# A change to a kernel

A Trainium2 kernel in raw Bass. Each change is traced through the code before it is run; then its result is given, and at the end why.

## The inputs

From the reference program:

~~~python
kernel_name = 'mk_gps_d2_gnn_r32_1842f0'
~~~

The reference program's inputs, by name, type and shape:

~~~text
x: float32 [625, 1024]
src: int32 [10625]
dst: int32 [10625]
edge_weight: float32 [10625]
L0_gnn_W: float32 [1024, 1024]
L0_mix_gamma1: float32 [1024]
L0_mix_beta1: float32 [1024]
L0_mix_wq: float32 [1024, 16, 64]
L0_mix_wk: float32 [1024, 16, 64]
L0_mix_wv: float32 [1024, 16, 64]
L0_mix_wo: float32 [16, 64, 1024]
L0_mix_w1: float32 [1024, 128]
L0_mix_b1: float32 [128]
L0_mix_w2: float32 [128, 1024]
L0_mix_b2: float32 [1024]
L0_ffn_gate_w: float32 [1024, 8]
L0_ffn_gate_up_w: float32 [8, 1024, 128]
L0_ffn_down_w: float32 [8, 64, 1024]
L1_gnn_rms_w: float32 [1024]
L1_gnn_W_down: float32 [1024, 256]
L1_gnn_Wl: float32 [256, 256]
L1_gnn_Wr: float32 [256, 256]
L1_gnn_att: float32 [4, 64]
L1_gnn_W_up: float32 [256, 1024]
L1_mix_Wq: float32 [1024, 1024]
L1_mix_Wk: float32 [1024, 1024]
L1_mix_Wv: float32 [1024, 1024]
L1_mix_Wo: float32 [1024, 1024]
L1_mix_bo: float32 [1024]
L1_mix_proj: float32 [266, 64]
L1_ffn_gate_w: float32 [16, 1024]
L1_ffn_We1: float32 [16, 511, 1024]
L1_ffn_be1: float32 [16, 511]
L1_ffn_We3: float32 [16, 511, 1024]
L1_ffn_be3: float32 [16, 511]
L1_ffn_We2: float32 [16, 1023, 512]
L1_ffn_be2: float32 [16, 1023]
L1_ffn_Ws1: float32 [1023, 1024]
L1_ffn_bs1: float32 [1023]
L1_ffn_Ws3: float32 [1023, 1024]
L1_ffn_bs3: float32 [1023]
L1_ffn_Ws2: float32 [1023, 1024]
L1_ffn_bs2: float32 [1023]
~~~

## The kernel

This version passes the check below. Parts that the changes do not touch are left out, as marked.

~~~python
from contextlib import ExitStack
import concourse.bass as bass
from concourse import mybir
F32 = mybir.dt.float32
BF16 = mybir.dt.bfloat16
F32R = mybir.dt.float32r
F16 = mybir.dt.float16
I32 = mybir.dt.int32
ACT = mybir.ActivationFunctionType
ALU = mybir.AluOpType
AX = mybir.AxisListType
P = 128
N = 625
T = 5
R = N // T
# ... lines 16 to 19 left out
EB = 85
EDGES = EB * R
M = 266
GH, GD = 4, 64
HID = GH * GD
# ... lines 25 to 28 left out
NBLK = (2 * N + NE1 * (BLK - 1)) // BLK
# ... lines 30 to 35 left out
        self.sem, self.n = sem, 0
    def mark(self, ins, by=1):
        ins.then_inc(self.sem, by)
        self.n += by
        return self.n
# ... lines 41 to 74 left out
    def issue(self, sp, until=None):
# ... lines 76 to 92 left out
def tok(t):
    return slice(t * R, (t + 1) * R)
def gps_kernel(nc, a, out):
    ctx = ExitStack()
    with ctx:
        def sem(name):
            return ctx.enter_context(nc.semaphore(name))
# ... lines 100 to 105 left out
        TABLE_ROWS = P * 3072
        tables_d = [dram(f"table{i}_d", (TABLE_ROWS, 2)) for i in range(2)]
        pairs_d = dram("pairs_d", (N, 2 * N))
        pid_d = dram("pid_d", (1, EDGES))
        xl_d = dram("xl_d", (N, HID))
        xr_d = dram("xr_d", (N, HID))
        score_d = dram("score_d", (TABLE_ROWS, GH))
        xn3_d = dram("xn3_d", (N, D))
        token_d = dram("token_d", (AHEAD * BLK, 2), I32)
        routed_d = dram("routed_d", (2 * N + AHEAD * BLK, D))
# ... lines 116 to 127 left out
        d_filled, d_emptied = sem("d_filled"), sem("d_emptied")
# ... lines 129 to 157 left out
        def after(eng, steps):
            eng.wait_ge(steps.sem, steps.n)
# ... lines 160 to 201 left out
        def pe_keep_busy(pe, n):
            sring.wait_empty(pe)
            for _ in range(n):
                pe.matmul(banks[7][:, 0:P], ones[:], ones[:], start=True, stop=True)
        def pe_transposes(pe, src, chunks=K):
            for k in range(chunks):
                ring = (dring, sring)[k % 2]
                bank = ring.produce(pe)
                for t in range(4):
                    ins = pe.transpose(bank[:, tok(t)], src[:, t, k * P:(k + 1) * P], ident[0:R, 0:R])
                ins.then_inc(ring.filled, 1)
            for g in range(chunks // 4):
                ring = (dring, sring)[g % 2]
                bank = ring.produce(pe)
                for j in range(4):
                    k = 4 * g + j
                    ins = pe.transpose(bank[:, tok(j)], src[:, 4, k * P:(k + 1) * P], ident[0:R, 0:R])
                ins.then_inc(ring.filled, 1)
        def evac_transposes(eng, ring, parity, dst, put, chunks=K, scaled=False):
# ... lines 221 to 223 left out
            for g in range(parity, chunks // 4, 2):
                bank = ring.consume(eng)
                if not scaled:
                    put(dst[:, 4 * g:4 * g + 4, 4 * R:N],
                        bank[:, 0:4 * R].rearrange("p (k r) -> p k r", k=4), 4 * g)\
                        .then_inc(ring.emptied, 1)
                else:
                    for j in range(4):
                        ins = put(dst[:, 4 * g + j, 4 * R:N], bank[:, tok(j)], 4 * g + j)
# ... lines 233 to 236 left out
        def pe_gemm_rows(pe, act_t, halves=2, chunks=K, beside=None):
            for h in range(halves):
                w = wt.take(pe)
                for t in range(T):
                    bank = dring.produce(pe)
                    for k in range(chunks):
                        ins = pe.matmul(bank[0:R, :], act_t[:, k, tok(t)], w[:, k * HALF:(k + 1) * HALF],
# ... lines 244 to 262 left out
        def pe_gemm_slot(pe, act_t, chunks):
            w = wt.take(pe)
            for h in range(2):
                for t in range(T):
                    bank = dring.produce(pe)
                    for k in range(chunks):
                        ins = pe.matmul(bank[0:R, :], act_t[:, k, tok(t)],
# ... lines 270 to 273 left out
        def rows_tiles(v, halves=2):
            for h in range(halves):
                for t in range(T):
                    yield t, slice(h * HALF, (h + 1) * HALF), dring.consume(v)[0:R, :]
        def cols_tiles(eng, halves=2, ring=dring):
            for m in range(4 * halves):
                for at, n in TOKEN_PIECES:
                    yield m, slice(at, at + n), ring.consume(eng)[:, 0:n]
        mid = scope()
        turned_a = sb("turned_a", [P, K, N], scope=mid)
        WIDE = 104
        flat_b = sb("flat_b", [P, T * HEADS * (DH + 1) + WIDE], scope=mid)
        flat_c = sb("flat_c", [P, T * D], scope=mid)
        flat_d = sb("flat_d", [P, T * HEADS * (DH + 1)], scope=mid)
        def as_turned(flat):
            return flat[:, 0:K * N].rearrange("p (k n) -> p k n", n=N)
# ... lines 290 to 294 left out
        CHUNKS, CHUNK = EB // CH_B, CH_B * R
# ... lines 296 to 310 left out
        pid = above(EB)
        pid_move = above(EB)
        edge_sums = above(2 * EB).rearrange("r (b k) -> r b k", k=2)
        edge_at = above(EB).bitcast(I32)
# ... lines 315 to 321 left out
        pairs = lower[0:R, 0:8 * N].rearrange("r (s k c) -> r s k c", s=2, k=2)
        adj_t = lower[0:R, 8 * N:13 * N].rearrange("r (s n) -> r s n", n=N)
# ... lines 324 to 334 left out
        ints, floats = flat_d[:, 0:4 * P].bitcast(I32), flat_d[:, 4 * P:8 * P]
# ... lines 336 to 343 left out
        with nc.Block() as block:
            @block.tensor
            def _(pe):
# ... lines 347 to 370 left out
                for t in range(T):
                    for p0, n in GROUPS:
                        bank = dring.produce(pe)
                        for p in range(p0, p0 + n):
                            ins = pe.matmul(bank[0:R, (p - p0) * PAIR:(p - p0 + 1) * PAIR], q_t[:, p, tok(t)],
# ... lines 376 to 380 left out
                def turn_adjacency(n):
# ... lines 382 to 386 left out
                    for s0, n in ((0, 4), (4, 1)):
                        bank = dring.produce(pe)
                        for j in range(n):
                            ins = pe.transpose(bank[0:R, tok(j)], weights[:, tok(s0 + j)], ident[0:R, 0:R])
                        ins.then_inc(d_filled, 1)
                    pe.wait_ge(d_filled, dring.made)
                    pe.sem_inc(adj_turned, 1)
                pe_gemm_rows(pe, ln1_t, beside=turn_adjacency)
            @block.gpsimd
            def _(pool):
# ... lines 397 to 401 left out
                pool.affine_select(out=ident[:], in_=ident[:], compare_op=ALU.not_equal, fill=1.0, base=0,
                                   pattern=[[-1, P]], channel_multiplier=1).then_inc(consts_made, 1)
                pool.affine_select(out=lower_tri, in_=lower_tri, compare_op=ALU.is_ge, fill=1.0, base=0,
                                   pattern=[[1, R]], channel_multiplier=-1).then_inc(spare_set, 1)
                pool.iota(spare_row.bitcast(I32), [[1, 1]], base=N * N, channel_multiplier=1).then_inc(spare_set, 1)
                pool.wait_ge(tables_clear, 32)
                for b in range(EB):
# ... lines 409 to 417 left out
                    pool.indirect_dma_start(
                        out=tables_d[b % 2], out_offset=bass.IndirectOffsetOnAxis(ap=edge_at[:, b:b + 1], axis=0),
                        in_=edge_sums[:, b, :], in_offset=None, compute_op=ALU.add).then_inc(added[b % 2], 16)
                def load_pairs(t):
                    for k in range(2):
                        pool.dma_start(pairs[:, t % 2, k, :],
                                       tables_d[k][0:N * N, :].rearrange("(d s) k -> d (s k)", s=N)[tok(t), :])\
                            .then_inc(pairs_in[t % 2], 16)
                pool.wait_ge(added[0], 16 * ((EB + 1) // 2))
                pool.wait_ge(added[1], 16 * (EB // 2))
# ... lines 428 to 430 left out
                for t in range(T):
# ... lines 432 to 435 left out
                    pool.dma_start(pairs_d[tok(t), :], pairs[:, t % 2, 0, :]).then_inc(pairs_out, 16)
# ... lines 437 to 440 left out
            def dve_ids(v):
# ... lines 442 to 447 left out
                ids_made.mark(v.tensor_copy(floats[0:EB, 0:2 * P].rearrange(halves, k=2)[:, :, 0:R],
                                            ints[0:EB, 0:2 * P].rearrange(halves, k=2)[:, :, 0:R]))
                step(v.tensor_copy(floats[0:R, 2 * P:].rearrange(halves, k=2)[:, :, 0:EB],
                                   ints[0:R, 2 * P:].rearrange(halves, k=2)[:, :, 0:EB]))
                v.tensor_copy(spare_f, spare_row[0:R, :].bitcast(I32)).then_inc(ids_made.sem, 1)
                ids_made.n += 1
                step(v.scalar_tensor_tensor(out=floats[0:EB, 0:R], in0=floats[0:EB, P:P + R], scalar=float(N),
                                            in1=floats[0:EB, 0:R], op0=ALU.mult, op1=ALU.add))
                step(v.scalar_tensor_tensor(out=pid, in0=floats[0:R, 3 * P:3 * P + EB], scalar=float(N),
                                            in1=floats[0:R, 2 * P:2 * P + EB], op0=ALU.mult, op1=ALU.add))
# ... lines 458 to 484 left out
            def _(v):
# ... lines 486 to 527 left out
                def keep_adjacency(n):
# ... lines 529 to 531 left out
                    v.tensor_copy(adj_t[:, 0:4, tok(t)], dring.consume(v)[0:R, 0:4 * R].rearrange("r (s n) -> r s n", n=R))\
                        .then_inc(d_emptied, 1)
                    v.tensor_copy(adj_t[:, 4, tok(t)], dring.consume(v)[0:R, 0:R]).then_inc(d_emptied, 1)
                dve_add_to_res(v, beside=keep_adjacency)
            @block.scalar
            def _(s):
# ... lines 538 to 545 left out
                s.dma_start(ints[0:EB, 0:R], a["src_rows"]).then_inc(ints_in, 16)
                s.dma_start(ints[0:EB, P:P + R], a["dst_rows"]).then_inc(ints_in, 16)
                s.dma_start(ints[0:R, 2 * P:2 * P + EB], a["src"]).then_inc(ints_in, 16)
                s.dma_start(ints[0:R, 3 * P:3 * P + EB], a["dst"]).then_inc(ints_in, 16)
                s.wait_ge(ids_made.sem, 4)
                s.dma_start(pid_d.rearrange("o (b e) -> (o b) e", e=R), floats[0:EB, 0:R]).then_inc(ids_out, 16)
# ... lines 552 to 564 left out
            def _(sp):
# ... lines 566 to 572 left out
                for table in tables_d:
                    sp.dma_start(table.rearrange("(p n c) k -> p n (c k)", p=P, c=HALF // 2),
# ... lines 575 to 579 left out
        mid_t = eq_buf[:, 0:N]
# ... lines 581 to 590 left out
        tile_order.insert(tile_order.index(("mlp", 2 * T - 1)), ("turn", 0))
        tile_order.append(("turn", 1))
        spare_at = [K * HID + 4 * HID]
# ... lines 594 to 612 left out
        no_edge_set, scores_clear = sem("no_edge_set"), sem("scores_clear")
        HALF_E = NE0 // 2
        gu_marks = {}
        def pe_logits(pe, act_t, gate, ne):
            bank = dring.produce(pe)
            for t in range(T):
                for k in range(K):
                    ins = pe.matmul(bank[0:R, t * GATE_W:(t + 1) * GATE_W], act_t[:, k, tok(t)],
                                    gate[:, k * ne:k * ne + GATE_W], start=(k == 0), stop=(k == K - 1))
            ins.then_inc(d_filled, 1)
        def dve_top2(v, r, ne, call):
# ... lines 624 to 632 left out
            v.sem_inc(router_sem[0], 1)
# ... lines 634 to 658 left out
        down_t = flat_b[:, 0:HID // P * N].rearrange("p (k n) -> p k n", n=N)
        xlr = flat_b[0:R, 2 * N:2 * N + T * 2 * HID].rearrange("r (t c) -> r t c", t=T)
        rms_scaled, xlr_made = sem("rms_scaled"), []
# ... lines 662 to 664 left out
        def pe_turn(pe, src, t, ready):
            pe.wait_ge(normed.sem, ready)
            for g, ring in ((0, dring), (1, sring)):
                bank = ring.produce(pe)
                for j in range(4):
                    ins = pe.transpose(bank[:, tok(j)], src[:, t, (4 * g + j) * P:(4 * g + j + 1) * P], ident[0:R, 0:R])
# ... lines 671 to 674 left out
            pe.wait_ge(s_emptied, mark[1])
        def keep_turned_rows(eng, ring, g, dst, t, copy):
            bank = ring.consume(eng)
            copy(dst[:, 4 * g:4 * g + 4, tok(t)], bank[:, 0:4 * R].rearrange("p (k r) -> p k r", k=4))\
                .then_inc(ring.emptied, 1)
        def dve_tile_var(v, t, eps):
            after(v, dve_step)
            dve_step.mark(v.bn_aggr(mv[:, t, :], stats[:, t, :, :].rearrange("p h s -> p (h s)")))
            after(v, dve_step)
            v.tensor_scalar(var_eps[:, t:t + 1], mv[:, t, 1:2], eps, None, ALU.add).then_inc(ln_var, 1)
            ln_calls[0] += 1
            return ln_calls[0]
        def dve_tile_norm(v, src, dst, t, call):
            v.wait_ge(ln_root, call)
            dve_step.mark(v.reciprocal(rstd[:, t:t + 1], root[:, t:t + 1]))
            after(v, dve_step)
            normed.mark(v.tensor_scalar(dst[:, t, :], src[:, t, :], mv[:, t, 0:1], rstd[:, t:t + 1],
                                        ALU.subtract, ALU.mult))
        def act_tile_root(s, t):
            act_calls[0] += 1
            s.wait_ge(ln_var, act_calls[0])
            s.activation(root[:, t:t + 1], var_eps[:, t:t + 1], ACT.Sqrt).then_inc(ln_root, 1)
# ... lines 697 to 702 stand in the diff
        gat_at = [0]
        def carve(floats, rows=R):
            gat_at[0] += floats
# ... lines 706 to 712 stand in the diff
        lrelu_flat = carve(GB * HID)
        lrelu = lrelu_flat.rearrange("r (b c) -> r b c", b=GB)
        src1_f, dst1_f = lrelu_flat[:, 0:EB], lrelu_flat[:, EB:2 * EB]
        xl_pad = carve(T * GH * P).rearrange("r (s h c) -> r s h c", s=T, h=GH)
        top = carve(T * GH).rearrange("r (t h) -> r t h", h=GH)
        gden = carve(T * GH).rearrange("r (t h) -> r t h", h=GH)
        sq = carve(2 * N, rows=P).rearrange("p (s n) -> p s n", s=2)
        MC = 89
        context = carve(2 * 3 * 2 * (DH + 1), rows=MC).rearrange("p (s c d) -> p s c d", s=2, c=3)
        gathered = [sem("gathered_0"), sem("gathered_1")]
# ... lines 723 to 757 stand in the diff
            after(v, gat_step)
            gat_step.mark(v.tensor_tensor(lrelu, lrelu, att_b.unsqueeze(1).to_broadcast([R, GB, HID]), ALU.mult))
# ... lines 760 to 768 stand in the diff
        neg_q = carve(T * HEADS).rearrange("r (t h) -> r t h", h=HEADS)
        neg_k = carve(T * HEADS).rearrange("r (t h) -> r t h", h=HEADS)
        SEL = 100
        pair_sel = sb("pair_sel", [P, SEL + HEADS - 2], scope=mix)
        kmax = carve(T * HEADS).rearrange("r (t h) -> r t h", h=HEADS)
        assert gat_at[0] <= 3 * 4096
        hmax = sb("hmax", [R, HEADS], scope=mix)
        gmax = sb("gmax", [HEADS, 1], scope=mix)
        gdiag = sb("gdiag", [HEADS, HEADS], scope=mix)
        kf_flat = sb("kf", [R, 2 * M], scope=mix)
        kf = kf_flat[:].rearrange("r (s m) -> r s m", s=2)
        qf_flat = sb("qf", [R, 2 * 3 * MC], scope=mix)
        qf = qf_flat[:].rearrange("r (s m) -> r s m", s=2)
        qf_t = sb("qf_t", [MC, 2, 3, R], scope=mix)
        q_top = sb("q_top", [R, 2, 2], scope=mix)
        row_den = sb("row_den", [R, T], scope=mix)
        eps_ratio = sb("eps_ratio", [P, 1], scope=mix)
        o1 = x_buf[0:R, 0:T * D].rearrange("r (t d) -> r t d", d=D)
        bo = q1_t[0:R, 0:2, 0:HALF]
        scores = ends_flat[:, 0:2 * GH * N].rearrange("r (s n h) -> r s n h", s=2, h=GH)
        counts = [flat[:, 0:2 * N].rearrange("r (n k) -> r n k", k=2) for flat in (lrelu_flat, wring[0:R, 2, 2048:])]
        probs = x_buf[0:R, 0:2 * GH * N].rearrange("r (s h n) -> r s h n", s=2, h=GH)
        probs_t = v1_flat[:, 0:2 * T * GH * R].rearrange("r (s a h d) -> r s a h d", s=2, a=T, h=GH)
        scale_diag = [flat[:, 0:GH * R].rearrange("r (h d) -> r h d", h=GH) for flat in (kf_flat, qf_flat)]
        gat_t = q1_t[:, 6:8, :]
# ... lines 794 to 802 stand in the diff
        CH = ((0, MC), (MC, MC), (2 * MC, M - 2 * MC))
        RATIO, EPS_F = float(M) ** -0.5, 1e-4
        UNITS, Q_LAG = HEADS * T, T
        hs_names = ("k_prod", "k_exp", "k_feat", "k_used", "q_prod", "q_top_made", "q_exp", "q_turned",
                    "q_feat", "q_used", "ctx_copied", "o_copied")
        hsem = {n: sem(n) for n in hs_names}
        score_in = [sem("score_in_0"), sem("score_in_1")]
        count_in = [sem("count_in_0"), sem("count_in_1")]
        TURN_AT = {2: 0, 4: 1, 6: 2, 7: 3, 8: 4}
        ROWS_AT = {4: 0, 6: 1, 7: 2, 8: 3, 9: 4}
        FIND_AT = {2: 2, 4: 3, 6: 4}
        WEIGH_AT = {0: 0, 1: 1, 3: 2, 5: 3, 7: 4}
        tops_made, exps_made, diags_made = sem("tops_made"), sem("exps_made"), sem("diags_made")
        soft = Steps(sem("soft"))
        gat_marks = {}
        with nc.Block() as block:
            @block.tensor
            def _(pe):
                def agg_tile(n):
                    h, t = agg_order[n]
                    bank = dring.produce(pe)
                    for s in range(T):
                        ins = pe.matmul(bank[0:R, :], adj_t[:, s, tok(t)], support[:, s, h * HALF:(h + 1) * HALF],
# ... lines 826 to 841 left out
                for kind, n in tile_order:
# ... lines 843 to 852 left out
                    pe.matmul(bank[0:R, :], mid_t[:, tok(t)], w[:, D + h * HALF:D + (h + 1) * HALF],
# ... lines 854 to 856 left out
                def turn_hidden(t):
                    pe.wait_ge(hidden_done, t + 1)
                    bank = sring.produce(pe)
                    for c in range(4):
                        ins = pe.transpose(bank[:, tok(c)], rows[:, t, c * P:(c + 1) * P], ident[0:R, 0:R])
                    ins.then_inc(s_filled, 1)
                    turned["hidden", t] = sring.made
                for h in range(2):
                    w = wt.take(pe)
                    for t in range(T):
# ... lines 867 to 869 left out
                        for k in range(K):
                            ins = pe.matmul(bank[0:R, :], x_t[:, k, tok(t)], w[:, k * HALF:(k + 1) * HALF],
# ... lines 872 to 888 left out
                for h in range(2):
                    for t in range(T):
# ... lines 891 to 893 left out
                        for k in range(4):
                            ins = pe.matmul(bank[0:R, :], x_t[:, k, tok(t)],
# ... lines 896 to 906 left out
                for n, (at, cols) in enumerate(TOKEN_PIECES):
# ... lines 908 to 910 left out
                    for m in range(2):
                        bank = dring.produce(pe)
                        for k in range(K):
                            ins = pe.matmul(bank[:, 0:cols], w[:, k * HID + m * P:k * HID + (m + 1) * P],
# ... lines 915 to 917 left out
                def ends(h, m):
# ... lines 919 to 921 left out
                    for t in range(T):
                        bank = dring.produce(pe)
                        for side in range(2):
                            for k in range(2):
                                at = K * HID + side * 2 * HID + k * HID
                                ins = pe.matmul(bank[0:R, side * HID:(side + 1) * HID], down_t[:, k, tok(t)],
                                                w[:, at:at + HID], start=(k == 0), stop=(k == 1))
# ... lines 929 to 934 left out
                def key_products(n):
                    pe.wait_ge(s_emptied, keys_made)
                    for u in range(n * KMAX_U, (n + 1) * KMAX_U):
                        h, t, p0 = u // T, u % T, DH * (u // T % 2)
                        bank = dring.produce(pe)
                        pe.matmul(bank[0:R, 0:M], k1_t[p0:p0 + DH, h // 2, tok(t)], proj[p0:p0 + DH, :],
# ... lines 941 to 943 left out
                for side in range(2):
                    bank = dring.produce(pe)
                    for k in range(K):
                        pe.wait_ge(squared.sem, side * K + k + 1)
                        at = HEADS - 2 - 2 * k
                        for t in range(T):
                            ins = pe.matmul(bank[0:R, t * SEL:(t + 1) * SEL], sq[:, k % 2, tok(t)],
# ... lines 951 to 954 left out
                    pe.sem_inc(d_filled, 1)
# ... lines 956 to 963 left out
                for u in range(UNITS + Q_LAG + 3):
                    h, t, p0 = u // T, u % T, DH * (u // T % 2)
                    if u < UNITS:
                        if u >= 1:
                            pe.wait_ge(hsem["k_exp"], u)
                        pe.matmul(banks[0][0:R, 0:M], k1_t[p0:p0 + DH, h // 2, tok(t)], proj[p0:p0 + DH, :],
                                  start=True, stop=True).then_inc(hsem["k_prod"], 1)
                    q = u - Q_LAG
                    if 0 <= q < UNITS:
# ... lines 973 to 975 left out
                        pe.matmul(banks[1 + q % 2][0:R, 0:M], q1_t[p0:p0 + DH, h // 2, tok(t)], proj[p0:p0 + DH, :],
# ... lines 977 to 1018 left out
                def turn_probs(t):
                    pe.wait_ge(diags_made, t + 1)
                    for a in range(T):
                        bank = sring.produce(pe)
                        for h in range(GH):
                            ins = pe.matmul(bank[0:R, tok(h)], probs[:, t % 2, h, tok(a)], scale_diag[t % 2][:, h, :],
# ... lines 1025 to 1027 left out
                def gat_rows(t):
                    pe.wait_ge(s_emptied, gat_marks["turned", t])
                    if t == 0:
                        pe.wait_ge(xl_in, 16 * GH)
                    bank = sring.produce(pe)
                    for pair in range(2):
                        for h in (2 * pair, 2 * pair + 1):
                            for a in range(T):
                                ins = pe.matmul(bank[:, tok(pair)], xl_pad[:, a, h, :], probs_t[:, t % 2, a, h, :],
                                                start=(h % 2 == 0 and a == 0), stop=(h % 2 == 1 and a == T - 1))
                    ins.then_inc(s_filled, 1)
                def attend(n):
                    if n in TURN_AT:
                        turn_probs(TURN_AT[n])
                    if n in ROWS_AT:
                        gat_rows(ROWS_AT[n])
                pe_gemm_rows(pe, k1_t, beside=attend)
                sring.wait_empty(pe)
                pe_gemm_slot(pe, gat_t, 2)
            @block.gpsimd
            def _(pool):
                pool_rank(pool, router, NE0, rank_made)
                pool.memset(no_edge[:], NO_EDGE).then_inc(no_edge_set, 1)
# ... lines 1051 to 1057 stand in the diff
                pool.memset(v1_flat[:, T * HEADS * (DH + 1):], 0.0).then_inc(v1_set, 1)
                pool.memset(pair_sel[:], 0.0).then_inc(v1_set, 1)
                pool.wait_ge(v1_set, 3)
# ... lines 1061 to 1082 stand in the diff
                def add_agg(n):
                    h, t = agg_order[n]
                    half = slice(h * HALF, (h + 1) * HALF)
                    bank = dring.consume(v)[0:R, :]
                    v.wait_ge(x_added[t], 16)
                    dve_step.mark(v.tensor_tensor(res[:, t, half], bank, res[:, t, half], ALU.add))
                    after(v, dve_step)
                    v.sem_inc(d_emptied, 1)
                def copy(o, i):
                    return v.tensor_copy(o, i)
                for n in range(EARLY_AGG):
                    add_agg(n)
                v.wait_ge(bias_in, 32)
                evac_transposes(v, dring, 0, q_t, lambda o, i, k: v.tensor_scalar(
                    o, i, gb[:, 0, k:k + 1], gb[:, 1, k:k + 1], ALU.mult, ALU.add), scaled=True)
                def add_output(n):
                    half = slice(n // T * HALF, (n // T + 1) * HALF)
                    v.wait_ge(mlp_out.sem, n + 1)
                    dve_step.mark(v.tensor_tensor(res[:, n % T, half], res[:, n % T, half], kp[:, n % T, half], ALU.add))
                    after(v, dve_step)
                    dve_half_stats(v, res, n % T, n // T)
                calls = {}
                for kind, n in tile_order:
# ... lines 1106 to 1159 left out
                for k in range(K):
                    part = wring[:, 5, k * HID:(k + 1) * HID]
# ... lines 1162 to 1177 left out
                        keep_turned_rows(v, dring, 0, x1_t, T - 1, copy)
                    for m in range(2):
                        bank = dring.consume(v)
                        v.tensor_copy(down_t[:, m, at:at + cols], bank[:, 0:cols]).then_inc(d_emptied, 1)
                after(v, normed)
                dve_step.mark(v.tensor_tensor(var_eps[:], rstd[:], rstd[:], ALU.mult))
                after(v, dve_step)
                dve_step.mark(v.tensor_tensor(var_eps[:], var_eps[:], mv[:, :, 1], ALU.mult))
                after(v, dve_step)
                v.tensor_scalar(var_eps[:], var_eps[:], 1e-6, None, ALU.add).then_inc(ln_var, 1)
                ln_calls[0] += 1
                v.wait_ge(ln_root, ln_calls[0])
                dve_step.mark(v.reciprocal(rstd[:], root[:]))
                after(v, dve_step)
                for t in range(T):
                    v.tensor_scalar(xlr[:, t, :], dring.consume(v)[0:R, :], rstd[:, t:t + 1], None, ALU.mult)\
                        .then_inc(d_emptied, 1)
                xlr_made.append(dring.taken)
                v.wait_ge(gat_in, 48)
                gat_step.mark(v.tensor_copy(src1_f, src1_i))
                gat_step.mark(v.tensor_copy(dst1_f, dst1_i))
                after(v, gat_step)
                gat_step.mark(v.scalar_tensor_tensor(out=src1_f, in0=dst1_f, scalar=float(N), in1=src1_f,
# ... lines 1201 to 1207 stand in the diff
                            yield
                for _ in all_steps(range(QK_GROUPS)):
                    pass
                v.wait_ge(v1_set, 5)
                for n, (t, cols, bank) in enumerate(rows_tiles(v)):
                    h0 = cols.start // DH
                    v.tensor_copy(v1[:, t, h0:h0 + HALF // DH, 0:DH],
                                  bank.rearrange("r (h d) -> r h d", d=DH)).then_inc(d_emptied, 1)
                    for u in range(n * KMAX_U, (n + 1) * KMAX_U):
                        product = dring.consume(v)
                        v.tensor_reduce(kmax[:, u % T, u // T:u // T + 1], product[0:R, 0:M], AX.X, ALU.max)\
                            .then_inc(d_emptied, 1)
                    if n in V_GROUP_AT:
                        for _ in edge_logits(v, V_GROUP_AT[n]):
                            pass
                for neg in (neg_q, neg_k):
                    bank = dring.consume(v)[0:R, 0:T * SEL].rearrange("r (t h) -> r t h", h=SEL)[:, :, 0:HEADS]
                    v.tensor_copy(neg[:], bank).then_inc(d_emptied, 1)
                v.wait_ge(d_emptied, dring.taken)
                v.tensor_reduce(hmax[:], kmax[:].rearrange("r t h -> r h t"), AX.X, ALU.max).then_inc(hmax_made, 1)
                bank = dring.consume(v)
                dve_step.mark(v.tensor_reduce(gmax[:], bank[0:HEADS, 0:R], AX.X, ALU.max))
                after(v, dve_step)
                v.sem_inc(d_emptied, 1)
                v.tensor_scalar(gdiag[:], ident[0:HEADS, 0:HEADS], gmax[:, 0:1], None, ALU.mult).then_inc(gdiag_made, 1)
                bank = dring.consume(v)[0:R, 0:HEADS]
                v.tensor_tensor(neg_k[:], neg_k[:], bank.unsqueeze(1).to_broadcast([R, T, HEADS]),
                                ALU.subtract).then_inc(d_emptied, 1)
                v.wait_ge(d_emptied, dring.taken)
                v.sem_inc(negs_made, 1)
                def find_top(t, h):
                    if h == 0:
                        v.wait_ge(score_in[t % 2], 32 * (t // 2 + 1))
                    soft.mark(v.tensor_reduce(top[:, t, h:h + 1], scores[:, t % 2, :, h], AX.X, ALU.max))
                    if h == GH - 1:
                        after(v, soft)
                        v.tensor_scalar(top[:, t, :], top[:, t, :], -1.0, None, ALU.mult).then_inc(tops_made, 1)
# ... lines 1245 to 1251 stand in the diff
                    q = u - Q_LAG
                    if 0 <= q < UNITS:
                        h, t = q // T, q % T
                        v.wait_ge(hsem["q_prod"], q + 1)
                        dve_step.mark(v.tensor_reduce(q_top[:, q % 2, 0:1], banks[1 + q % 2][0:R, 0:M], AX.X, ALU.max))
                        after(v, dve_step)
                        v.tensor_tensor(q_top[:, q % 2, 1:2], neg_q[:, t, h:h + 1], q_top[:, q % 2, 0:1],
                                        ALU.subtract).then_inc(hsem["q_top_made"], 1)
                    q = u - Q_LAG - 3
                    if 0 <= q < UNITS and q % T == T - 1:
                        h = q // T
                        v.wait_ge(hsem["q_used"], q + 1)
                        rows_o = banks[6 + h % 2][0:R, 0:T * (DH + 1)].rearrange("r (t d) -> r t d", d=DH + 1)
                        dve_step.mark(v.reciprocal(row_den[:], rows_o[:, :, DH]))
                        after(v, dve_step)
                        v.tensor_tensor(o1[:, :, h * DH:(h + 1) * DH], rows_o[:, :, 0:DH],
                                        row_den[:].unsqueeze(2).to_broadcast([R, T, DH]), ALU.mult)\
                            .then_inc(hsem["o_copied"], 1)
                    k = u - 2
                    if 0 <= k < UNITS and k % T == T - 1:
                        h = k // T
                        v.wait_ge(hsem["k_used"], k + 1)
# ... lines 1274 to 1279 left out
                    if u in LATE_STEP_AT:
                        next(late, None)
                for _ in late:
                    pass
                v.wait_ge(hsem["o_copied"], HEADS)
                evac_transposes(v, dring, 0, k1_t, lambda o, i, k: v.tensor_copy(o, i))
                def weigh(t):
                    v.wait_ge(count_in[t % 2], 32 * (t // 2 + 1))
                    soft.mark(v.tensor_tensor(counts[t % 2][:, tok(t), 1], counts[t % 2][:, tok(t), 1],
# ... lines 1289 to 1321 left out
            def _(s):
# ... lines 1323 to 1349 left out
                def keep_hidden(t):
                    s.activation(x_t[:, 0:4, tok(t)], sring.consume(s)[:, 0:4 * R].rearrange("p (k r) -> p k r", k=4),
# ... lines 1352 to 1422 left out
                def keep_rows(t):
                    s.activation(gat_t[:, :, tok(t)], sring.consume(s)[:, 0:2 * R].rearrange("p (k r) -> p k r", k=2),
# ... lines 1425 to 1431 left out
                    if t:
                        keep_rows(t - 1)
                    if t + 2 < T:
                        exps(t + 2)
                keep_rows(T - 1)
            @block.sync
            def _(sp):
                sp.dma_start(b1_col[:], a["L0_b1"]).then_inc(bias_in, 16)
                sp.dma_start(bcast[:], a["L0_b2"].to_broadcast([R, D])).then_inc(bias_in, 16)
                sp.wait_ge(d_filled, mlp_tiles[-1])
                wt.issue(sp, until=GNN_LOAD + 3)
                sp.wait_ge(no_edge_set, 1)
                for part in range(2):
                    sp.dma_start(score_d.rearrange("(q p n c) h -> q p n (c h)", q=2, p=P, c=HALF // GH)[part],
                                 no_edge[:].unsqueeze(1).to_broadcast([P, 12, HALF])).then_inc(scores_clear, 16)
                wt.issue(sp, until=GNN_LOAD + 4)
                sp.wait_ge(*wt.freed[GATE_UP_LOAD])
                sp.dma_start(src1_i, a["src"]).then_inc(gat_in, 16)
                sp.dma_start(dst1_i, a["dst"]).then_inc(gat_in, 16)
                sp.dma_start(att_b, a["att"].to_broadcast([R, HID])).then_inc(gat_in, 16)
                sp.wait_ge(d_emptied, xlr_made[0])
                for r0, n in ((0, 112), (112, R - 112)):
# ... lines 1454 to 1459 stand in the diff
                    sp.dma_start(xl_pad[:, :, h, h % 2 * GD:(h % 2 + 1) * GD],
                                 xl_d.rearrange("(t p) d -> p t d", p=R)[:, :, h * GD:(h + 1) * GD]).then_inc(xl_in, 16)
                def load_split(to, rows, done):
                    for r0, n in ((0, 112), (112, R - 112)):
                        sp.dma_start(to[r0:r0 + n], rows[r0:r0 + n]).then_inc(done, 16)
                def load_scores(t):
                    load_split(scores[:, t % 2, :, :].rearrange("r n h -> r (n h)"),
# ... lines 1467 to 1473 stand in the diff
                sp.wait_ge(hsem["q_used"], UNITS)
                sp.dma_start(bo, a["L1_bo"].to_broadcast([R, D]).rearrange("r (a c) -> r a c", a=2)).then_inc(bias_in, 16)
                for t in range(2, T):
                    sp.wait_ge(exps_made, t - 1)
                    load_scores(t)
                    sp.wait_ge(diags_made, t - 1)
                    load_counts(t)
                wt.issue(sp, until=FFN_LOADS)
        mix.close()
        mid.close()
        ffn = scope()
        shared = sb("shared", [R, T, D], scope=ffn)
        w_pick = sb("w_pick", [R, 2, T], scope=ffn)
        slot_i = sb("slot_i", [R, 2, T], I32, scope=ffn)
        expert_i = sb("expert_i", [1, AHEAD], I32, scope=ffn)
        node_of = sb("node_of", [P, AHEAD, 2], I32, scope=ffn)
        pairs_i = sb("pairs_i", [1, 1], I32, scope=ffn)
        nodes_in, xn3_out = sem("nodes_in"), sem("xn3_out")
        s12 = scope()
        x3_t = sb("x3_t", [P, K, N], scope=s12)
        hid_t = sb("hid_t", [P, K, N], scope=s12)
        gate16 = sb("gate16", [P, (K - 1) * NE1 + GATE_W], scope=s12)
        bs13 = sb("bs13", [P, 2, K], scope=s12)
        bs2_b = sb("bs2_b", [R, D], scope=s12)
        hid_sq = sb("hid_sq", [P, N], scope=s12)
        sq_sum = sb("sq_sum", [P, N], scope=s12)
        r1 = Router(sb, s12, "r1", NE1)
        earlier = sb("earlier", [P, P], scope=s12)
        before = sb("before", [R, T + 1, NE1], scope=s12)
# ... lines 1503 to 1507 left out
        blk_i = sb("blk_i", [1, AHEAD], I32, scope=s12)
# ... lines 1509 to 1512 left out
        node_id = sb("node_id", [R, 2, T, 2], I32, scope=s12)
        no_node = sb("no_node", [P, AHEAD, 2], I32, scope=s12)
# ... lines 1515 to 1522 left out
        def load_expert(sp, expert, m, slot):
            sp.dma_start(wring[:, slot, :], expert_rows[bass.ds(expert * 3 + m, 1), :, :]
                         .rearrange("m p c -> (m p) c")).then_inc(wt.loaded[slot], 16)
        with nc.Block() as block:
            @block.tensor
            def _(pe):
# ... lines 1529 to 1564 left out
            def _(v):
# ... lines 1566 to 1578 left out
                v.sem_inc(hits_made, 1)
# ... lines 1580 to 1582 left out
                v.sem_inc(d_emptied, 1)
                step(v.tensor_scalar(blocks[:], count[:], 0.0, None, ALU.is_gt))
                for n in range(1, -(-N // BLK)):
# ... lines 1586 to 1614 left out
                v.sem_inc(slots_made, 1)
                for n, (m, cols, bank) in enumerate(cols_tiles(v)):
# ... lines 1617 to 1620 left out
                    v.sem_inc(units_made, 1)
# ... lines 1622 to 1626 left out
                v.sem_inc(time_clipped, 1)
# ... lines 1628 to 1630 left out
            def _(s):
# ... lines 1632 to 1634 left out
                for m in range(K):
                    for at, n in TOKEN_PIECES:
# ... lines 1637 to 1640 left out
                        s.sem_inc(half_made, 1)
# ... lines 1642 to 1645 left out
            def _(pool):
# ... lines 1647 to 1651 left out
                ffn_consts.mark(pool.affine_select(out=earlier[:], in_=earlier[:], compare_op=ALU.is_ge, fill=1.0,
                                                   base=0, pattern=[[-1, P]], channel_multiplier=1))
                for n in range(2):
                    for place in range(2):
                        ffn_consts.mark(pool.iota(node_id[:, n, :, place], [[R, T]], base=n * place * N,
                                                  channel_multiplier=1))
                ffn_consts.mark(pool.iota(no_node[:, :, 1], [[1, AHEAD]], base=2 * N, channel_multiplier=AHEAD))
                ffn_consts.mark(pool.iota(blk_i[:], [[1, AHEAD]], base=0, channel_multiplier=0))
# ... lines 1660 to 1665 left out
                for n in range(2):
                    for t in range(T):
                        pool.indirect_dma_start(
                            out=token_d, out_offset=bass.IndirectOffsetOnAxis(ap=slot_i[:, n, t:t + 1], axis=0),
                            in_=node_id[:, n, t, :], in_offset=None).then_inc(tokens_out, 16)
# ... lines 1671 to 1686 left out
            def _(sp):
# ... lines 1688 to 1709 left out
        index_of = sb("index_of", [P, 2], I32, scope=s13)
        place_of = sb("place_of", [P, 2], I32, scope=s13)
# ... lines 1712 to 1725 left out
        S, TIMES, WT, DOT, E, ROOT, INV, A, Y0, C, TMP, HALVES = (
            slice(0, 3), slice(3, 6), slice(6, 8), slice(8, 10), 10, 11, 12, 13, 14, slice(15, 17), slice(17, 20),
            slice(20, 23))
# ... lines 1729 to 1741 left out
        with nc.Block() as block:
# ... lines 1743 to 1751 left out
            def load_biases(s, j, parity):
                expert = s.value_load(expert_i[0:1, bass.ds(j, 1)], min_val=0, max_val=NE1 - 1)
                s.dma_start(b13[:, parity, :], bias_rows[bass.ds(expert, 1), :, :]
                            .rearrange("e p c -> (e p) c")).then_inc(biases_in[parity], 16)
                s.dma_start(b2_b[:, parity, :], a["expert_b2"][bass.ds(expert, 1), :].to_broadcast([P, D]))\
                    .then_inc(biases_in[parity], 16)
            @block.tensor
            def _(pe):
# ... lines 1760 to 1766 left out
                def routed(j, i, s, first):
# ... lines 1768 to 1784 left out
                    if not (first and s == 0):
# ... lines 1786 to 1813 left out
            def _(v):
# ... lines 1815 to 1818 left out
                def routed(j, i, s, first):
# ... lines 1820 to 1831 left out
                    if not (first and s == 0):
# ... lines 1833 to 1840 left out
                    if not first:
# ... lines 1842 to 1849 left out
                def root_of(dst, value, halves):
                    v.sem_inc(to_root.sem, 1)
# ... lines 1852 to 1893 left out
                v.sem_inc(scales_made, 1)
# ... lines 1895 to 1897 left out
                for t in range(T):
# ... lines 1899 to 1905 left out
                    v.sem_inc(second_added, 1)
# ... lines 1907 to 1922 left out
            def _(s):
# ... lines 1924 to 1935 left out
                def routed(j, i, p, first):
# ... lines 1937 to 1964 left out
            def _(pool):
                def gather(j, s, index):
                    pool.indirect_dma_start(out=picked[:, s, :], out_offset=None, in_=xn3_d,
                                            in_offset=bass.IndirectOffsetOnAxis(ap=index, axis=0))\
                        .then_inc(picked_in[s], 16)
                def routed(j, i, s, first):
# ... lines 1971 to 1973 left out
                    pool.tensor_copy(index_of[:, s:s + 1], node_of[:, bass.ds(j + 2, 1), 0]).then_inc(index_copied, 1)
                    if not first:
                        pool.wait_ge(stored[s], 16 * i)
                    pool.tensor_copy(place_of[:, s:s + 1], node_of[:, bass.ds(j, 1), 1]).then_inc(index_copied, 1)
                    pool.wait_ge(index_copied, 2 * j + 2)
                    pool.sem_inc(gather_ready, 1)
                    gather(j + 2, s, index_of[:, s:s + 1])
                    pool.wait_ge(o_made, 2 * j + 2)
                    pool.sem_inc(place_ready, 1)
                    pool.indirect_dma_start(out=routed_d,
                                            out_offset=bass.IndirectOffsetOnAxis(ap=place_of[:, s:s + 1], axis=0),
                                            in_=out_rows[:, s, :], in_offset=None).then_inc(stored[s], 16)
# ... lines 1986 to 1994 left out
            def _(sp):
                def routed(j, i, s, first):
                    if first:
                        return
                    expert = sp.value_load(expert_i[0:1, bass.ds(j, 1)], min_val=0, max_val=NE1 - 1)
# ... lines 2000 to 2004 left out
                for p in range(2):
                    sp.wait_ge(stored[p], pairs * 16)
                    sp.sem_inc(blocks_done, 1)
                sp.wait_ge(blocks_done, 2)
                by_token = routed_d[0:2 * N, :].rearrange("(n t p) d -> t p n d", n=2, t=T)
# ... lines 2010 to 2026 left out
def arrays_of(x, src, dst, edge_weight, **w):
# ... lines 2028 to 2033 left out
    r["src"] = np.asarray(src).reshape(R, EB)
    r["dst"] = np.asarray(dst).reshape(R, EB)
    r["src_rows"], r["dst_rows"] = r["src"].T, r["dst"].T
    r["edge_w"] = np.asarray(edge_weight).reshape(R, EB).T.reshape(1, EDGES)
# ... lines 2038 to 2050 left out
    r["att"] = w["L1_gnn_att"].reshape(1, HID)
# ... lines 2052 to 2071 left out
def kernel(**inputs):
# ... lines 2073 to 2078 left out
    result = nc.dram_tensor("result", (N, D), F32, kind="ExternalOutput").ap()
# ... lines 2080 to 2082 left out
~~~

## The check

Each version is built for the chip and then run in the instruction-level simulator with its race detector on. The run must end, and the outputs must be finite and agree with the reference within bounds. A version can fail by a data race, a semaphore race, a deadlock, NaN or inf, wrong values, a read of memory that it has not written, or a refusal by the build. The simulator fills memory that was never written with NaN and refuses most reads of bytes that still belong to an earlier tile. The race detector takes semaphore waits and drains, with what follows from them, as order. Queue order serves between TensorE's matmuls and transposes, except in the row-tile case below; on another engine it does not order a compute instruction's write after an earlier compute instruction's read, whatever the distance. It also counts as data races, when nothing orders them, two engines on one PSUM bank and 32-partition quadrant, reads included; two matmuls from different row tiles of one tiling mode into one bank and quadrant; and two Pool instructions in which different Q7 cores both read or both write the same 16 partitions, the cores being counted from each operand's start partition. A wait on an engine's compute instruction covers its earlier compute instructions. Most reads of SBUF or PSUM bytes last written under another tensor's name are refused, padding included.

## Change 1, to the kernel above

~~~diff
--- before.py
+++ after.py
@@ -697,6 +697,7 @@
         mix = scope()
         x_buf = flat_d
         EBL = EB + T
+        SCATTER_LAG = 13
         GB = 5
         GROUPS_E = EB // GB
         gat_buf = wring[:, 3:6, :].rearrange("p s c -> p (s c)")
@@ -706,7 +707,7 @@
             return gat_buf[0:rows, gat_at[0] - floats:gat_at[0]]
         logit = carve(EBL * GH).rearrange("r (b h) -> r b h", h=GH)
         att_b = carve(HID)
-        src1_i, dst1_i, cell_i = carve(EB).bitcast(I32), carve(EB).bitcast(I32), carve(EBL).bitcast(I32)
+        src1_i, dst1_i, cell_i = carve(EB).bitcast(I32), carve(EB).bitcast(I32), carve(EB).bitcast(I32)
         ends_flat = carve(4 * GB * HID)
         gl, gr = (ends_flat[:, k * 2 * GB * HID:(k + 1) * 2 * GB * HID].rearrange("r (s b c) -> r s b c", s=2, b=GB)
                   for k in range(2))
@@ -723,35 +724,23 @@
         group_used, logits_made = sem("group_used"), sem("logits_made")
         gat_step, cells_made = Steps(sem("gat_step")), sem("cells_made")
         gat_in, scores_out, xl_zero, xl_in = sem("gat_in"), sem("scores_out"), sem("xl_zero"), sem("xl_in")
-        def gather_block(pool, g, j):
-            b = g * GB + j
+        def gather_block(pool, b):
+            g, j = b // GB, b % GB
             if g >= 2 and j == 0:
                 pool.wait_ge(group_used, g - 1)
             for table, index, to in ((xl_d, src1_i, gl), (xr_d, dst1_i, gr)):
-                if g < GROUPS_E:
-                    pool.indirect_dma_start(
-                        out=to[:, g % 2, j, :], out_offset=None, in_=table,
-                        in_offset=bass.IndirectOffsetOnAxis(ap=index[:, b:b + 1], axis=0))\
-                        .then_inc(gathered[g % 2], 16)
-                else:
-                    pool.dma_start(to[:, g % 2, j, :], table[tok(j), :]).then_inc(gathered[g % 2], 16)
-        def scatter_block(pool, g, j):
-            b = g * GB + j
-            if j == 0:
-                pool.wait_ge(logits_made, g + 1)
-            if b:
-                pool.wait_ge(scores_out, 16 * b)
+                pool.indirect_dma_start(
+                    out=to[:, g % 2, j, :], out_offset=None, in_=table,
+                    in_offset=bass.IndirectOffsetOnAxis(ap=index[:, b:b + 1], axis=0))\
+                    .then_inc(gathered[g % 2], 16)
+        def scatter_block(pool, b):
+            if b % GB == 0:
+                pool.wait_ge(logits_made, b // GB + 2)
+            pool.wait_ge(scores_out, 16 * (b + 1))
             pool.indirect_dma_start(
                 out=score_d, out_offset=bass.IndirectOffsetOnAxis(ap=cell_i[:, b:b + 1], axis=0),
                 in_=logit[:, b, :], in_offset=None).then_inc(scores_out, 16)
-        def edge_logits(v, g):
-            v.wait_ge(gathered[g % 2], 2 * GB * 16 * (g // 2 + 1))
-            if g:
-                v.wait_ge(logits_made, g)
-            gat_step.mark(v.tensor_tensor(lrelu, gl[:, g % 2, :, :], gr[:, g % 2, :, :], ALU.add))
-            after(v, gat_step)
-            v.sem_inc(group_used, 1)
-            yield
+        def logits_of(v, first):
             gat_step.mark(v.scalar_tensor_tensor(out=lrelu, in0=lrelu, scalar=0.2, in1=lrelu,
                                                  op0=ALU.mult, op1=ALU.max))
             yield
@@ -760,9 +749,23 @@
             yield
             after(v, gat_step)
             v.tensor_reduce(
-                logit[:, g * GB:(g + 1) * GB, :].rearrange("r b h -> r (b h)"),
+                logit[:, first:first + GB, :].rearrange("r b h -> r (b h)"),
                 lrelu.rearrange("r b (h d) -> r (b h) d", d=GD), AX.X, ALU.add).then_inc(logits_made, 1)
             yield
+        def loop_logits(v):
+            gat_step.mark(v.tensor_tensor(lrelu, xlr[:, :, 0:HID], xlr[:, :, HID:], ALU.add))
+            after(v, gat_step)
+            for _ in logits_of(v, EB):
+                pass
+        def edge_logits(v, g):
+            v.wait_ge(gathered[g % 2], 2 * GB * 16 * (g // 2 + 1))
+            v.wait_ge(logits_made, g + 1)
+            gat_step.mark(v.tensor_tensor(lrelu, gl[:, g % 2, :, :], gr[:, g % 2, :, :], ALU.add))
+            after(v, gat_step)
+            v.sem_inc(group_used, 1)
+            yield
+            for _ in logits_of(v, g * GB):
+                yield
         q1_t, k1_t = turned_a, as_turned(flat_c)
         v1_flat = flat_b[0:R, :]
         v1 = v1_flat[:, 0:T * HEADS * (DH + 1)].rearrange("r (t h d) -> r t h d", t=T, h=HEADS)
@@ -794,9 +797,10 @@
         DN = float(DH) ** -0.25
         KMAX_U = HEADS * T // (2 * T)
         QK_GROUPS = 5
-        V_GROUP_AT = {1: 5, 4: 6, 6: 7, 9: 8}
+        V_GROUP_AT = {1: 5, 3: 6, 6: 7, 8: 8}
         LATE_GROUP = QK_GROUPS + len(V_GROUP_AT)
-        LATE_STEP_AT = {6 + 21 * g // 2 + 2 * n for g in range(GROUPS_E + 1 - LATE_GROUP) for n in range(4)}
+        LATE_STEP_AT = {1 + n for n in range(4)} | {
+            8 + 47 * g // 5 + n for g in range(GROUPS_E - LATE_GROUP - 1) for n in (0, 1, 3, 4)}
         v1_set, hmax_made, gdiag_made = sem("v1_set"), sem("hmax_made"), sem("gdiag_made")
         squared, squares_used = Steps(sem("squared")), sem("squares_used")
         negs_made, ratio_set, features_set = sem("negs_made"), sem("ratio_set"), sem("features_set")
@@ -1051,7 +1055,6 @@
                 for t in range(T):
                     pool.wait_ge(normed.sem, LN_MLP + t + 1)
                     pool.dma_start(res[:, t, :], a["x"][tok(t), :], accum_op=ALU.add).then_inc(x_added[t], 16)
-                pool.wait_ge(scores_clear, 32)
                 pool.wait_ge(scratch_out, 64)
                 pool.memset(eps_ratio[:], EPS_F * RATIO).then_inc(ratio_set, 1)
                 pool.memset(v1[:, :, :, DH:DH + 1], 1.0).then_inc(v1_set, 1)
@@ -1061,22 +1064,16 @@
                 pool.memset(pair_sel[0:DH, HEADS - 2:HEADS - 1], -0.5).then_inc(v1_set, 1)
                 pool.memset(pair_sel[DH:P, HEADS - 1:HEADS], -0.5).then_inc(v1_set, 1)
                 pool.wait_ge(v1_set, 5)
-                for t in range(T):
-                    pool.iota(cell_i[:, EB + t:EB + t + 1], [[1, 1]], base=t * R * (N + 1), channel_multiplier=N + 1)\
-                        .then_inc(cells_made, 1)
                 pool.wait_ge(gat_in, 48)
-                for g in range(2):
-                    for j in range(GB):
-                        gather_block(pool, g, j)
-                pool.wait_ge(cells_made, T + 1)
+                for b in range(2 * GB):
+                    gather_block(pool, b)
+                pool.wait_ge(cells_made, 1)
                 pool.memset(xl_pad, 0.0).then_inc(xl_zero, 1)
-                pool.wait_ge(scores_clear, 32)
-                for g in range(GROUPS_E + 2):
-                    for j in range(GB):
-                        if g + 2 <= GROUPS_E:
-                            gather_block(pool, g + 2, j)
-                        if g:
-                            scatter_block(pool, g - 1, j)
+                for b in range(2 * GB, EB + SCATTER_LAG):
+                    if b < EB:
+                        gather_block(pool, b)
+                    if b >= SCATTER_LAG:
+                        scatter_block(pool, b - SCATTER_LAG)
             @block.vector
             def _(v):
                 dve_layer_norm(v, res, kp, 1e-6, halves_done=True)
@@ -1201,7 +1198,9 @@
                                                      op0=ALU.mult, op1=ALU.add))
                 after(v, gat_step)
                 v.tensor_copy(cell_i[:, 0:EB], src1_f).then_inc(cells_made, 1)
-                v.wait_ge(cells_made, T + 1)
+                v.wait_ge(cells_made, 1)
+                v.wait_ge(d_emptied, xlr_made[0])
+                loop_logits(v)
                 def all_steps(groups):
                     for g in groups:
                         for _ in edge_logits(v, g):
@@ -1245,7 +1244,7 @@
                 def find_tops(t):
                     for h in range(GH):
                         find_top(t, h)
-                late = all_steps(range(LATE_GROUP, GROUPS_E + 1))
+                late = all_steps(range(LATE_GROUP, GROUPS_E))
                 v.memset(qf[:, :, M:3 * MC], 0.0).then_inc(features_set, 1)
                 v.memset(context[:, :, :, DH + 1:], 0.0).then_inc(features_set, 1)
                 for u in range(UNITS + Q_LAG + 4):
@@ -1454,6 +1453,10 @@
                     for table, at in ((xl_d, 0), (xr_d, HID)):
                         sp.dma_start(table.rearrange("(t p) d -> p t d", p=R)[r0:r0 + n],
                                      xlr[r0:r0 + n, :, at:at + HID]).then_inc(scratch_out, 16)
+                sp.wait_ge(scores_clear, 32)
+                sp.wait_ge(logits_made, 1)
+                sp.dma_start(score_d[0:N * (N + 1), :].rearrange("(t p m) h -> p t m h", t=T, m=N + 1)[:, :, 0, :],
+                             logit[:, EB:, :]).then_inc(scores_out, 16)
                 wt.issue(sp, until=24)
                 sp.wait_ge(xl_zero, 1)
                 for h in range(GH):
@@ -1467,7 +1470,7 @@
                                score_d[0:N * N, :].rearrange("(d n) h -> d (n h)", n=N)[tok(t), :], score_in[t % 2])
                 def load_counts(t):
                     load_split(counts[t % 2].rearrange("r n k -> r (n k)"), pairs_d[tok(t), :], count_in[t % 2])
-                sp.wait_ge(scores_out, 16 * EBL)
+                sp.wait_ge(scores_out, 16 * (EB + 1))
                 for t in range(2):
                     load_scores(t)
                     load_counts(t)
~~~

### Trace

1. The hunks in order, without judgement.
 - Hunk 1 adds `SCATTER_LAG = 13`.
 - Hunk 2 cuts `cell_i` from EBL = 90 to EB = 85 columns, so later carves in `gat_buf` move down by 5 floats.
 - Hunk 3 indexes `gather_block`/`scatter_block` by b, drops the self-loop gathers, and moves the thresholds on `logits_made` and `scores_out` up by one.
 - Hunks 3 and 4 split out `logits_of`. Hunk 4 adds `loop_logits`, which reads `xlr` on the Vector engine, and `edge_logits` now waits `logits_made >= g + 1`.
 - Hunk 5 changes `V_GROUP_AT` and `LATE_STEP_AT`.
 - Hunk 6 drops one `scores_clear` wait on Pool.
 - Hunk 7 drops the self-loop iotas and rewrites the gather/scatter loop.
 - Hunk 8 lowers the `cells_made` wait, adds a wait on `d_emptied` and calls `loop_logits(v)`.
 - Hunk 9 ends `late` at GROUPS_E.
 - Hunk 10 makes SP write the 625 diagonal rows of `score_d` from `logit[:, EB:, :]`.
 - Hunk 11 changes the final `scores_out` wait to 16·86.

2. `cell_i`. Remaining uses are `cell_i[:, 0:EB]` and `cell_i[:, b:b + 1]` with b at most 84. All fit in 85 columns. The space shrinks, so no sum is due. Closed.

3. Shapes of the diagonal. `score_d[0:N*(N+1)]` is 625·626 = 391250 rows, below TABLE_ROWS = 393216. With t = 5 and m = 626, p is 125. Index `[:, :, 0, :]` leaves [125, 5, 4], which matches `logit[:, 85:90, :]`. Row (t·125 + p)·626 equals n·N + n, the diagonal cell; the last is 390624 = N·N − 1. The source takes partitions from dim 0 only. Closed.

4. Does an edge with src = dst clash with the diagonal row? The edge's logit uses xl[n] and xr[n], the same value as the loop's. The order is also fixed: scatter 0 waits `scores_out >= 16`, which only the SP write can supply, as each scatter waits for all before it. Scatter b waits 16(b + 1), the last 16·85, and SP then waits 16·86. Every increment is ordered with its wait. The clearing of `score_d` precedes through `sp.wait_ge(scores_clear, 32)`, so for the scatters the removed Pool waits follow transitively.

5. `logits_made`. `loop_logits` gives 1 and group g gives g + 2. Scatter b waits b//5 + 2, at b % 5 = 0: for b = 0 it is 2 (group 0), for b = 40 it is 10 (group 8), for b = 80 it is 18 (group 16). `edge_logits` for g = 0 waits 1, so the loop's reduce has finished reading `lrelu` before it is overwritten. SP's wait for 1 is met by the loop only. Consistent.

6. Can the new Pool loop deadlock? Gathers for b = 0..9 go first. At b = 10 `group_used >= 1` is asked, and group 0 is gathered. At b = 13 scatter 0 asks `logits_made` 2, from group 0 alone. A middle trip, b = 53: gather 53, then scatter 40, which needs group 8, gathered up to b = 44. From b = 85 to 97 only scatters 72..84 run. No group waits on a scatter that waits on it. Semaphore `gathered[g % 2]` for group g + 2 is issued only after `group_used` reaches g + 1, so parities do not mix. SP's new wait on `logits_made` holds back `wt.issue(sp, until=24)`, but the Vector engine reaches `loop_logits` after `gat_in` 48, the `xlr` banks and its own steps, none of which needs those later loads as printed. Closed.

7. Step counts. GROUPS_E = 17, LATE_GROUP = 5 + 4 = 9, so `late` has groups 9..16, 8·4 = 32 yields. `LATE_STEP_AT` has 4 + 7·4 = 32 entries: g = 0 gives 8, 9, 11, 12 and g = 6 gives 64, 65, 67, 68. A tail `for _ in late` also drains. Closed.

8. Operands of `loop_logits`. `xlr[:, :, 0:HID]` is [125, 5, 256] and `lrelu` is [125, 5, 256] with GB = T = 5. Both inputs are SBUF at partition 0. `src1_f` and `dst1_f` lie in `lrelu_flat`; their last reader is the copy into `cell_i`, finished by `v.wait_ge(cells_made, 1)`. `att_b` is covered by `gat_in` 48. The writes of `xlr` are covered by `v.wait_ge(d_emptied, xlr_made[0])`. The read is therefore of written data.

9. Who overwrites `xlr` after that read? `xlr = flat_b[0:R, 2 * N:2 * N + T * 2 * HID]` covers columns 1250 to 3809. `v1_flat = flat_b[0:R, :]` is the same memory, with `v1` over its first T·HEADS·(DH + 1) columns. On Pool:
 `pool.wait_ge(scratch_out, 64)` then `pool.memset(v1[:, :, :, DH:DH + 1], 1.0)`.
 With DH = 64 and rows of 65 columns, the memset writes column 64 + 65k: k = 19 gives 1299, within t = 0's xl part (1250..1505), and k = 24 gives 1624, within its xr part. All 125 rows are hit, so the bytes are shared with the two inputs of the new add.

10. Is the memset ordered after the add? `scratch_out` 64 comes from the four SP DMAs (2 row pieces × 2 tables) that copy `xlr` to `xl_d` and `xr_d`. They wait `d_emptied >= xlr_made[0]`, the same point that the add waits for. Before the change, these DMAs were the printed readers of `xlr`, and the wait covered them. The add on the Vector engine is a new reader, and it increments only `gat_step`, later `logits_made`. The Pool lines before the memset, as printed, wait on `normed`, `x_added`'s source conditions and `scratch_out`; the first Pool wait on `cells_made` or `logits_made` comes after the memset. SP's `logits_made` wait stands after the scratch DMAs, so it does not delay `scratch_out`.

11. Could the Vector engine always be earlier by some chain? After the last `xlr` write it still waits `gat_in`, then does two copies, a multiply-add and the `cell_i` copy before the add. None of these precedes a scratch DMA. The Trainium skill's overview states that engines run in parallel and synchronise only through semaphores; unsynchronised access to one memory is a hazard. No semaphore links the add to the memset, so the read and write race whatever the timing. If the memset were first, the add would also take 1.0 in those columns.

12. The V values written later by the Vector engine into `v1` come after the loop on the same engine, past `v.wait_ge(logits_made, ...)` in `edge_logits`, so that overwrite closes. Likewise `xl_pad` and `gat_buf` are disjoint from `flat_b`.

13. Weighing: counts, thresholds, diagonal indices and the Pool loop hold. One fault stands: Pool's `v1` ones memset against the new Vector read of `xlr`, with `scratch_out` covering only the DMA readers. It is met before anything numerical, and a detector working on semaphore order should report it on every schedule. The forecast is a data race in SBUF.

Verdict before the run: it fails with a data race (chance of passing: 5 in 100).

### Result

The version failed with a data race.

~~~text
RaceCondition: Single-core race (core 0)
WRITE(flat_b) without proper synchronization with prior op READ(flat_b) which is DVE instruction #540, but this WRITE is only synchronized with DVE instructions through #535.
Prior Instruction I-6544 : DVE TensorTensor wait:S[d_emptied]>=169 out=[dt.float32@wring_set+18279:[[24576, 125], [1, 1280]]] in=[dt.float32@flat_b_set+1250:[[5304, 125], [512, 5], [1, 256]], dt.float32@flat_b_set+1506:[[5304, 125], [512, 5], [1, 256]]] op=AluOpType.add  update:S[gat_step]++1
Current Instruction I-5229 :  PL Memset out=[dt.float32@flat_b_set+64:[[5304, 125], [65, 80]]] mode=Const constant=1065353216  update:S[v1_set]++1
~~~

## Trying a fix

Steps 9 to 11 found it: DVE #540, I-6544, is `loop_logits`' add reading `flat_b` from columns 1250 and 1506; I-5229 is Pool's ones memset from column 64, step 65, ordered only through DVE #535. Pool needs a wait on `logits_made`, which covers the add.

~~~diff
--- before.py
+++ after.py
@@ -1058,4 +1058,5 @@
                 pool.wait_ge(scratch_out, 64)
                 pool.memset(eps_ratio[:], EPS_F * RATIO).then_inc(ratio_set, 1)
+                pool.wait_ge(logits_made, 1)
                 pool.memset(v1[:, :, :, DH:DH + 1], 1.0).then_inc(v1_set, 1)
                 pool.memset(v1_flat[:, T * HEADS * (DH + 1):], 0.0).then_inc(v1_set, 1)
~~~

The first `logits_made` increment belongs to the loop's reduce, which follows the add, so the memset comes after both reads. Group 0 waits for that count before it raises the semaphore again. No deadlock is visible: Vector asks for `v1_set` only after `loop_logits`, whose inputs need nothing from Pool past this point. What remains is a second fault in left-out lines or in the early writes of `lrelu`, which seems less likely than a pass. Chance of passing: 85 in 100.

The patched version stopped with an error in the simulator.

~~~text
RuntimeError: Attempt to update semaphore #167 scores_out in software dma but it must start at 0 and instead its value is 16
~~~

### A second try, on top of the first

The first fault is gone: the run gets past the memset's race to one that it hid. The simulator wants `scores_out` at 0 when a software DMA first uses it, and finds 16. The 16 is from SP's diagonal DMA, added by the change; the software DMA is Pool's scatter 0, which `pool.wait_ge(scores_out, 16 * (b + 1))` makes wait for exactly those 16. The Trainium skill's DMA page likewise asks for a dedicated semaphore at 0 at first DMA use. A repair must count the SP write elsewhere and keep the order. `scores_clear` is already raised by SP's own two clears to 32, so the diagonal takes it to 48. Scatter 0 then waits 48, scatter b waits 16·b, and SP at last 16·85. The other semaphores that Pool's printed DMAs here raise, `gathered` and `x_added`, show no SP increment.

~~~diff
--- before.py
+++ after.py
@@ -737,5 +737,8 @@
             if b % GB == 0:
                 pool.wait_ge(logits_made, b // GB + 2)
-            pool.wait_ge(scores_out, 16 * (b + 1))
+            if b:
+                pool.wait_ge(scores_out, 16 * b)
+            else:
+                pool.wait_ge(scores_clear, 48)
             pool.indirect_dma_start(
                 out=score_d, out_offset=bass.IndirectOffsetOnAxis(ap=cell_i[:, b:b + 1], axis=0),
@@ -1458,5 +1461,5 @@
                 sp.wait_ge(logits_made, 1)
                 sp.dma_start(score_d[0:N * (N + 1), :].rearrange("(t p m) h -> p t m h", t=T, m=N + 1)[:, :, 0, :],
-                             logit[:, EB:, :]).then_inc(scores_out, 16)
+                             logit[:, EB:, :]).then_inc(scores_clear, 16)
                 wt.issue(sp, until=24)
                 sp.wait_ge(xl_zero, 1)
@@ -1472,5 +1475,5 @@
                 def load_counts(t):
                     load_split(counts[t % 2].rearrange("r n k -> r (n k)"), pairs_d[tok(t), :], count_in[t % 2])
-                sp.wait_ge(scores_out, 16 * (EB + 1))
+                sp.wait_ge(scores_out, 16 * EB)
                 for t in range(2):
                     load_scores(t)
~~~

Only Pool's scatters now raise `scores_out`, so it starts at 0. SP waits 32 on `scores_clear` before the diagonal DMA adds 16, so 48 means that clears and diagonal have landed. Each scatter waits for the one before, so 16·85 at SP implies the diagonal too. No semaphore is added and no new cycle appears. The risk left is a later fault, in the scatters or the reads of scores, that this stop hid. Chance of passing: 88 in 100.

The patched version passed the check.

The runs confirm both parts: the first patch removed the race and left the semaphore error, and with both patches the check passes, though not on a chip. The second fault lay in printed lines, the SP diagonal write and Pool's scatter 0, and not in left-out lines or in the writes of `lrelu`, where the first try looked for one. The two patches together cure both faults. The first gives up one overlap, as Pool's first gathers, which stand after the ones memset, now also wait for the loop's reduce. `scores_clear` now counts the clears and the diagonal write. No third place to mend shows in the printed lines.

## Why change 1 failed

The first rule, from the overview page, is that engines run in parallel and only semaphores order them. Before the change the self-loop rows were read back from `xl_d` and `xr_d`, so the SP copies were the only printed later readers and `scratch_out` sufficed. On a chip an early memset could put 1.0 into the self-loop logits' inputs (not run).

The second rule, from the message and the DMA page, is that a semaphore that software DMAs raise must be dedicated and at 0 at its first software DMA use. The message applies it to the first software DMA: SP's write found `scores_out` at 0, but it left 16 there for Pool's scatter 0. Before the change only Pool's scatters raised `scores_out` in the printed lines.

The trace in hindsight. The forecast was right about the first failure. Steps 9 to 11 decided it: they placed columns 1299 and 1624 inside the read, and saw that `scratch_out` covers only the SP copies. The result settles the doubt about an ordering chain between the add and the memset: there was none.

Step 13 is false where it says "One fault stands", since there was a second, and where it says that "the Pool loop" holds, since scatter 0 meets `scores_out` at 16. Step 4 had its makings in hand, that scatter 0 waits for 16 which only the SP write can supply, but judged the order alone and did not ask whether `scores_out` may be above 0 when a software DMA first uses it.

To carry over. When a change adds a reader of a buffer, as here an engine that reads it directly instead of through its DRAM copy, check every later write to the same bytes under another view, and whether its wait covers the new reader or only the old readers. When it would put any other increment on a semaphore that Pool's DMAs raise, keep that semaphore dedicated and count the other write elsewhere, so that it is still 0 at their first use.
